# A change to a kernel

A Trainium2 kernel in raw Bass for eight cores. Each change is traced through the code before it is run; then its result is given, and at the end why.

## The inputs

From the reference program:

~~~python
kernel_name = 'mk_hybrid_d1_jaxref_r8_c9af60'
~~~

The reference program's inputs, by name, type and shape, before any split over the cores:

~~~text
L0_attn_a_hidden_states: float32 [8, 256, 128]
L0_attn_a_in_proj_w: float32 [512, 128]
L0_attn_a_conv_w: float32 [256, 1, 4]
L0_attn_a_conv_b: float32 [256]
L0_attn_a_A_log: float32 [4]
L0_attn_a_dt_w: float32 [4, 256]
L0_attn_a_dt_b: float32 [4]
L0_attn_a_B_w: float32 [256, 256]
L0_attn_a_C_w: float32 [256, 256]
L0_attn_a_D: float32 [4]
L0_attn_a_ln_w: float32 [256]
L0_attn_a_ln_b: float32 [256]
L0_attn_a_out_proj_w: float32 [128, 256]
L0_attn_b_W_DQ: float32 [64, 8]
L0_attn_b_W_UQ: float32 [8, 64]
L0_attn_b_W_DKV: float32 [128, 8]
L0_attn_b_W_UKV: float32 [16, 128]
L0_attn_b_W_QR: float32 [64, 8]
L0_attn_b_W_KR: float32 [64, 8]
L0_attn_b_W_O: float32 [8, 8]
L0_attn_b_q_norm_w: float32 [8]
L0_attn_b_k_norm_w: float32 [8]
L0_ffn_shared_w1: float32 [512, 128]
L0_ffn_shared_w2: float32 [128, 512]
L0_ffn_experts_w1: float32 [8, 512, 128]
L0_ffn_experts_w2: float32 [8, 128, 512]
L0_ffn_gate_w: float32 [8, 128]
~~~

## The kernel

This version passes the check below. Parts that the changes do not touch are left out, as marked.

~~~python
from contextlib import ExitStack
import numpy as np
import concourse.bass as bass
from concourse import mybir
F32 = mybir.dt.float32
F32R = mybir.dt.float32r
BF16 = mybir.dt.bfloat16
U32 = mybir.dt.uint32
I32 = mybir.dt.int32
ALU = mybir.AluOpType
ACT = mybir.ActivationFunctionType
AX = mybir.AxisListType
CORES = 8
P = 128
LN_EPS = 1e-5
RMS_EPS = 1.1920929e-07
MASKED = -1e30
def hybrid_kernel(nc, x, front_w, mamba_w, moe_w, latent_w, low_w, w_o_t, out):
    C, D = x.shape[1], x.shape[2]
    T = C * P
# ... lines 21 to 26 stand in the diff
    H = 16
    HD = D // H
    HG = 4
    NG = H // HG
    TILES = NG * C
    NSEC = 4
    SLOT = 32
    DEC = T + P
# ... lines 35 to 38 left out
    with ExitStack() as ctx:
        def sb(name, shape, dt=F32, stack=ctx):
            return stack.enter_context(nc.sbuf_tensor(name, shape, dt))
        def sem(name):
            return ctx.enter_context(nc.semaphore(name))
        PS = ctx.enter_context(nc.psum_tensor("PS", [P, 8, 512], F32))
        X = sb("X", [P, C, D])
        ident = sb("ident", [P, 2 * P])
# ... lines 47 to 49 left out
        xn = sb("xn", [P, C, D])
# ... lines 51 to 61 left out
        mamba_s = sb("mamba_s", [P, mamba_w.shape[1]])
        latent_s = sb("latent_s", [P, 3 * HD])
        low_s = sb("low_s", [64, 4 * HD])
        w_o_s = sb("w_o_s", [HD, HD])
# ... lines 66 to 69 left out
        w_in_s = field(front_s, 2 * DI)
        conv_w_s = field(front_s, KI * TAPS).rearrange("p (k t) -> p k t", k=KI)
        conv_b_s = field(front_s, KI)
        skip_s = field(front_s, KI)
        at[0] = 0
        dt_w_s = field(mamba_s, KI * NH).rearrange("p (k h) -> p k h", k=KI)
        bc_s = field(mamba_s, 2 * KI * DI)
        w_out_s = field(mamba_s, KI * D).rearrange("p (k n) -> p k n", k=KI)
        gate_w_s = field(mamba_s, NE)
        a_log_s, dt_b_s = (field(mamba_s, NH) for _ in range(2))
        ln_ws_s, ln_bs_s = (field(mamba_s, KI) for _ in range(2))
        qn_s, kn_s = (field(mamba_s, HD) for _ in range(2))
        small = sb("small", [HD, NSEC * HD])
        av = sb("av", [HD, HD])
# ... lines 84 to 105 left out
        mamba = ExitStack()
        raw = sb("raw", [P, 1 + NE, 2, HID], stack=mamba)
        xn_t = sb("xn_t", [P, TAPS - 1 + T], stack=mamba)
        w_tap = sb("w_tap", [P, TAPS, P], stack=mamba)
        conv_o = sb("conv_o", [P, T], stack=mamba)
        xs_t = sb("xs_t", [P, KI, T], stack=mamba)
        z_act = sb("z_act", [P, C, DI], stack=mamba)
        xdt = sb("xdt", [P, C, DI], stack=mamba)
        ea = sb("ea", [P, NH], stack=mamba)
        nabs, vp, u, lg, DT_s, la, AB = (sb(f"dt_{n}", [P, C, NH], stack=mamba)
                                         for n in ("nabs", "vp", "u", "lg", "DT", "la", "AB"))
# ... lines 117 to 122 stand in the diff
        dec = sb("dec", [P, NH, DEC], stack=mamba)
        mix = sb("mix", [P, NH, DEC], stack=mamba)
        yst = sb("yst", [P, C, 6], stack=mamba)
        ymv = sb("ymv", [P, C, 2], stack=mamba)
        ylg = sb("ylg", [P, C], stack=mamba)
        yrs = sb("yrs", [P, C], stack=mamba)
        gated = sb("gated", [P, C, DI], stack=mamba)
        g_t = sb("g_t", [P, C, DI], stack=mamba)
        mamba.close()
# ... lines 132 to 146 left out
        probs = sb("probs", [P, 3, HG, DEC], stack=attn)
# ... lines 148 to 151 left out
        s_x = sem("s_x"); s_front = sem("s_front"); s_mw = sem("s_mw"); s_aw = sem("s_aw"); s_out = sem("s_out")
        s_raw = [sem(f"s_raw{k}") for k in range(1 + NE)]
        s_hi_a = sem("s_hi_a"); s_w_lo = sem("s_w_lo")
        s_const = sem("s_const"); s_ident = sem("s_ident"); s_rep = sem("s_rep"); s_head_in = sem("s_head_in")
        s_mv = sem("s_mv"); s_ln_lg = sem("s_ln_lg"); s_rs = sem("s_rs"); s_xn = sem("s_xn")
        s_stats = sem("s_stats"); s_x1 = sem("s_x1")
        s_zero = sem("s_zero"); s_xn_ps = sem("s_xn_ps"); s_xnt_a = sem("s_xnt_a"); s_xnt_d = sem("s_xnt_d")
        s_xc_ps = sem("s_xc_ps"); s_z_ps = sem("s_z_ps");
# ... lines 160 to 172 stand in the diff
        m_xt_ps = sem("m_xt_ps"); m_xh = pair("m_xh"); m_xl = sem("m_xl"); m_xt = pair("m_xt")
        m_lg_ps = sem("m_lg_ps"); m_lg = pair("m_lg"); m_gap = pair("m_gap"); m_th = pair("m_th")
        m_gates = pair("m_gates"); m_gates_ps = sem("m_gates_ps"); m_gates_t = pair("m_gates_t")
        m_gates_d = pair("m_gates_d"); m_gb = [pair(f"m_gb{i}_") for i in range(2)]
        m_up = pair("m_up"); m_hi = pair("m_hi"); m_lo = pair("m_lo"); m_down = pair("m_down")
        m_gated = pair("m_gated"); m_acc = pair("m_acc"); m_acc_ps = pair("m_acc_ps"); m_res = pair("m_res")
        s_aw_ps = sem("s_aw_ps"); s_small = sem("s_small"); s_qrow = sem("s_qrow"); s_small2 = sem("s_small2")
        s_wrep = sem("s_wrep"); s_wall = sem("s_wall"); s_rowk = sem("s_rowk"); s_pads = sem("s_pads")
        s_xa_ps = sem("s_xa_ps"); s_xat = sem("s_xat"); s_qkvm_ps = sem("s_qkvm_ps"); s_sq = sem("s_sq"); s_kw = sem("s_kw")
        s_v = sem("s_v"); s_k2 = sem("s_k2"); s_q1 = sem("s_q1"); s_qhi = sem("s_qhi")
        s_qlo = sem("s_qlo"); s_khi = sem("s_khi"); s_klo = sem("s_klo"); s_kt_ps = sem("s_kt_ps"); s_qt_ps = sem("s_qt_ps")
        s_qt = sem("s_qt"); s_kz_a = sem("s_kz_a"); s_kz_d = sem("s_kz_d"); s_kt = sem("s_kt"); s_kz_p = sem("s_kz_p")
        s_seen = sem("s_seen"); s_m_ps = sem("s_m_ps"); s_max = sem("s_max")
        s_nm = sem("s_nm"); s_q2_ps = sem("s_q2_ps"); s_q2 = sem("s_q2"); s_e_ps = sem("s_e_ps"); s_exp = sem("s_exp")
        s_pv = sem("s_pv"); s_ot = sem("s_ot"); s_ot_d = sem("s_ot_d");
        s_ox = sem("s_ox"); s_or = sem("s_or"); s_div = sem("s_div")
        block = ctx.enter_context(nc.Block())
        EARLY = 4
        def rows(c):
            return slice(c * P, (c + 1) * P)
# ... lines 193 to 195 left out
            return (0, 6) if g < NG - 1 else (4, 2)
        def o_bank(g):
            return 7 if g < NG - 1 else 3
        def chunks(n):
            return [slice(0, 2 * T)] if n < UNITS - 1 else [slice(0, T), slice(T, 2 * T)]
        def whole(n, cols):
            return PS[:, n % RING, cols] if n < UNITS - 1 else h_last[:, cols]
# ... lines 203 to 211 stand in the diff
        picked = picks[:, 32:32 + C * NE].rearrange("p (c e) -> p c e", c=C)
        ln_rs = [PS[:, 3 - c, 511:512] for c in range(C)]
        turned = PS[:, 6:6 + C, 0:P]
        def projected(bank, n):
            return PS[:, bank:bank + n, :].rearrange("p i (c n) -> p (i c) n", c=C)[:, :, 0:NSEC * HG * HD]
        def section(b, s):
            n = HG * HD
            return projected(2 * b, 2)[:, :, s * n:(s + 1) * n].rearrange("p t (j e) -> p t j e", j=HG)
        def part(t, b):
            return t[:, TILES // 2 * b:TILES // 2 * (b + 1), :, :]
        def slots(pad, b, first, n):
            return part(pad, b)[:, :, :, first * HD:(first + n) * HD].rearrange("p t j (a e) -> p (t j) a e", a=n)
        def wide(t, b, n):
            return part(t, b).rearrange("p t j e -> p (t j) e").unsqueeze(2).broadcast_to((P, TILES // 2 * HG, n, HD))
        @block.sync
# ... lines 227 to 235 stand in the diff
                sp.wait_ge(m_gates_t[m], 1)
                sp.dma_start(gates_d[m], gates_t[:, :]).then_inc(m_gates_d[m], 16)
                sp.wait_ge(m_gates_d[m], 16)
                for i, (e0, e1) in enumerate(((0, 2), (2, NE))):
                    sp.dma_start(gates_b[:, e0:e1, :].rearrange("p e t -> p (e t)"),
                                 gates_d[m][C * e0:C * e1, :].rearrange("(o j) p -> o (j p)", o=1)
                                 .broadcast_to((P, (e1 - e0) * T))).then_inc(m_gb[i][m], 16)
            sp.wait_ge(m_res[1], 1)
            sp.dma_start(out[:, 0, :], X[:, 0, :]).then_inc(s_out, 16)
            sp.wait_ge(s_out, 16 * C)
        @block.gpsimd
        def _(pool):
# ... lines 248 to 251 left out
            def constants():
                pool.memset(ident[:, :], 0.0).then_inc(s_const, 1)
                pool.wait_ge(s_const, 1)
                pool.affine_select(out=ident[:, 0:P], in_=ident[:, 0:P], compare_op=ALU.not_equal, fill=1.0,
# ... lines 256 to 258 left out
                pool.tensor_copy(rep8[:, :, :], ident[0:HD, 0:HD].unsqueeze(1).broadcast_to((HD, H, HD))).then_inc(s_rep, 1)
# ... lines 260 to 269 left out
            def masks():
                pool.iota(iota_i[:, :], pattern=[[1, NE]], base=0, channel_multiplier=0).then_inc(s_const, 1)
                pool.wait_ge(s_const, 5)
                pool.wait_ge(s_zero, 3)
                pool.tensor_copy(iota[:, :], iota_i[:, :]).then_inc(s_const, 1)
                pool.affine_select(out=mask_ts[:, :, :], in_=mask_ts[:, :, :], compare_op=ALU.is_ge, fill=MASKED,
                                   base=0, pattern=[[0, 4], [-1, P]], channel_multiplier=1).then_inc(s_const, 1)
                pool.affine_select(out=mask_st[:, :, :], in_=mask_st[:, :, :], compare_op=ALU.is_ge, fill=MASKED,
                                   base=0, pattern=[[0, 4], [1, P]], channel_multiplier=-1).then_inc(s_const, 1)
                pool.tensor_copy(ident_b[:, :], ident[:, 0:P]).then_inc(s_const, 1)
            def mamba_weights():
# ... lines 281 to 288 stand in the diff
            def query_row():
                pool.wait_ge(s_small, 3)
                pool.tensor_tensor(small[:, 3 * HD:4 * HD], small[:, 3 * HD:4 * HD], qn_s[0:HD, :], ALU.mult).then_inc(s_qrow, 1)
            def attention_weights():
                pool.wait_ge(s_wrep, 1)
                pool.wait_ge(s_head_in, 2)
# ... lines 295 to 307 left out
            def late_keys():
                pool.wait_ge(s_pads, 6)
                pool.wait_ge(s_kt, 1)
                for j in range(HG):
                    lanes = slice(SLOT * j, SLOT * (j + 1))
                    pool.tensor_copy(k_z[lanes, NG - 1, j, :], k_t[lanes, 1, :]).then_inc(s_kz_p, 1)
            def hide_future(g):
                pairs = [[0, HG], [1, P]]
                for c, at_ in enumerate((0, T)):
                    pool.wait_ge(s_exp, 2 * g + c + 1)
                    pool.affine_select(out=probs[:, g % 3, :, at_:at_ + P], in_=probs[:, g % 3, :, at_:at_ + P],
# ... lines 319 to 331 stand in the diff
            attention_pads()
            late_keys()
            pool.wait_ge(s_kz_p, HG)
            for g in range(NG - 1):
                hide_future(g)
        @block.scalar
        def _(act):
            def both_logs():
                act.preload_act_table_set("natural_log_exp_and_others")
            def ln_root(n):
                for c in range(C):
                    act.wait_ge(s_mv, C * n + c + 1)
                    act.activation(ln_lg[:, c:c + 1], ln_mv[:, c, 1:2], ACT.Ln, bias=LN_EPS).then_inc(s_ln_lg, 1)
                    act.wait_ge(s_ln_lg, C * n + c + 1)
                    act.activation(ln_rs[c], ln_lg[:, c:c + 1], ACT.Exp, scale=-0.5).then_inc(s_rs, 1)
            def round_high(k, part):
                act.wait_ge(s_raw[k], 16)
                act.copy(w_hi[:, k, part, :], raw[:, k, part, :]).then_inc(s_hi_a, 1)
            def mamba_act():
# ... lines 351 to 354 left out
                act.wait_ge(s_xn_ps, 1)
                act.copy(xn_t[:, TAPS - 1:TAPS - 1 + P], PS[:, 0, 0:P]).then_inc(s_xnt_a, 1)
# ... lines 357 to 359 left out
                act.activation(xs_t[:, 0, :], PS[:, 2, 0:T], ACT.Silu, bias=conv_b_s[:, 0:1]).then_inc(s_xs, 1)
                act.wait_ge(s_tap, TAPS)
                act.activation(xs_t[:, 1, :], conv_o[:, :], ACT.Silu).then_inc(s_xs, 1)
# ... lines 363 to 366 left out
                act.activation(u[:, :, :], nabs[:, :, :], ACT.Exp).then_inc(s_u, 1)
                act.wait_ge(s_u, 1)
                act.activation(lg[:, :, :], u[:, :, :], ACT.Ln, bias=1.0).then_inc(s_lg, 1)
                act.wait_ge(s_mw, 16)
                act.activation(ea[:, :], a_log_s, ACT.Exp).then_inc(s_ea, 1)
                act.wait_ge(s_la, 1)
# ... lines 373 to 378 stand in the diff
                    act.copy(c_t[:, k, :], PS[:, (1, 7)[k], 0:T]).then_inc(s_ct, 1)
# ... lines 380 to 400 stand in the diff
                    round_high(EARLY, part)
                act.wait_ge(s_aw_ps, 3)
                act.copy(wa_rep[:, :], PS[:, 7, 0:NSEC * HD]).then_inc(s_wrep, 1)
                ln_root(1)
                act.preload_act_table(ACT.Silu)
            def moe_act(m):
# ... lines 407 to 418 left out
                act.copy(xt[:, :].rearrange("p (c t) -> p c t", c=C), turned).then_inc(m_xt[m], 1)
# ... lines 420 to 422 left out
                act.activation(th[:, :], gap[:, :], ACT.Tanh, scale=0.5).then_inc(m_th[m], 1)
# ... lines 424 to 427 left out
            def attn_act():
                both_logs()
                ln_root(2)
                for c in range(C):
                    act.wait_ge(s_xa_ps, c + 1)
                    act.copy(xa_t[:, rows(c)], turned[:, c, :]).then_inc(s_xat, 1)
                def squares(b):
                    act.wait_ge(s_qkvm_ps, b + 1)
                    act.activation(sq[:, 4 * b:4 * b + 4, :], projected(2 * b, 2)[:, :, 0:2 * HG * HD], ACT.Square,
                                   scale=HD ** -0.5).then_inc(s_sq, 1)
                def log(b):
                    act.wait_ge(s_ss, b + 1)
                    act.activation(part(ss, b), part(ss, b), ACT.Ln, bias=RMS_EPS).then_inc(s_sslg, 1)
                def root(b):
                    act.wait_ge(s_sslg, b + 1)
                    act.activation(part(ss, b), part(ss, b), ACT.Exp, scale=-0.5).then_inc(s_rr, 1)
                def key_high(b):
                    act.wait_ge(s_k2, b + 1)
                    act.copy(slots(k_pad, b, 0, 2).bitcast(F32R), wide(k2, b, 2)).then_inc(s_khi, 1)
                def query_high(b):
                    act.wait_ge(s_q1, b + 1)
                    act.copy(slots(q_pad, b, 0, 3)[:, :, 0:3:2, :].bitcast(F32R), wide(q1, b, 2)).then_inc(s_qhi, 1)
                def value_columns(b):
                    act.wait_ge(s_k2, b + 1)
                    act.copy(part(v_pad, b)[:, :, :, 0:HD], section(b, 2)).then_inc(s_v, 1)
                def turned_keys(g):
                    act.wait_ge(s_kt_ps, 1)
                    for j in range(HG // 2):
                        lanes = slice(SLOT * j, SLOT * (j + 1))
                        act.copy(k_z[lanes, g, j, :], PS[lanes, 4, g * T:(g + 1) * T]).then_inc(s_kz_a, 1)
                def turned_queries(g):
                    act.wait_ge(s_qt_ps, 1)
                    act.copy(q_t[:, 0, g, :], PS[:, 7, g * T:(g + 1) * T]).then_inc(s_qt, 1)
                def queries_out(g):
                    act.wait_ge(s_q2_ps, g + 1)
                    act.copy(q_t[:, 1, g, :], PS[:, 3, 0:T]).then_inc(s_q2, 1)
                def values_out(g):
                    act.wait_ge(s_pv, g + 1)
                    act.copy(o_t[:, g, :], PS[:, o_bank(g), 0:T]).then_inc(s_ot, 1)
# ... lines 467 to 484 left out
                act.copy(k_t[:, :, :], PS[:, 5, :].rearrange("p (g t) -> p g t", g=2)).then_inc(s_kt, 1)
                act.wait_ge(s_qt_ps, 2)
                act.copy(q_t[:, 0, 2:NG, :], PS[:, 3, :].rearrange("p (g t) -> p g t", g=2)).then_inc(s_qt, 1)
                act.wait_ge(s_kt, 1)
                for j in range(HG):
                    lanes = slice(SLOT * j, SLOT * (j + 1))
                    act.copy(k_z[lanes, 2, j, :], k_t[lanes, 0, :]).then_inc(s_kz_a, 1)
                for g in range(NG):
# ... lines 493 to 500 left out
                    act.activation(probs[:, g % 3, :, 0:T], PS[:, wide_:wide_ + 2, :].rearrange("p k (j t) -> p (k j) t", j=2),
                                   ACT.Exp).then_inc(s_exp, 1)
                    act.wait_ge(s_e_ps, 2 * g + 2)
                    act.activation(probs[:, g % 3, :, T:DEC], PS[:, narrow, :].rearrange("p (j t) -> p j t", j=HG),
                                   ACT.Exp).then_inc(s_exp, 1)
# ... lines 506 to 509 left out
            moe_act(1)
            act.wait_ge(m_res[1], C)
            act.dma_start(out[:, 1, :], X[:, 1, :]).then_inc(s_out, 16)
        @block.tensor
        def _(pe):
            eye = ident[:, 0:P]
            def keep_clock(n, bank):
# ... lines 517 to 534 stand in the diff
                pe.wait_ge(s_zero, 4)
                for t in range(TAPS):
                    pe.wait_ge(s_w_tap, t // (TAPS // 2) + 1)
                    mm = pe.matmul(PS[:, 2, 0:T], w_tap[:, t, :], xn_t[:, t:t + T], start=t == 0, stop=t == TAPS - 1)
                mm.then_inc(s_xc_ps, 1)
                for c in range(C):
                    first = TAPS - 1 + c * P
# ... lines 542 to 560 stand in the diff
                                     start=k == 0 and place == 0, stop=k == KI - 1 and (place == 1 or bank > 0))
                def turned_decays(half):
                    for h in (2 * half, 2 * half + 1):
                        for c in range(C):
                            at_ = (h % 2) * T + c * P
                            mm = pe.transpose(PS[:, 2 + half, at_:at_ + P], AB[:, c, h:h + 1].broadcast_to((P, P)), eye)
                    mm.then_inc(s_ab_ps, 1)
                project(0, 0, 0, 0, 0)
                project(0, 0, 0, 0, 1)
                project(0, 0, 1, 1, 0)
                project(0, 0, 1, 1, 1).then_inc(s_b_ps, 1)
                pe.wait_ge(s_ab, 1)
                turned_decays(0)
                project(1, 1, 0, 0, 0)
# ... lines 575 to 580 stand in the diff
                pe.wait_ge(s_bt, 1)
                lanes = [slice(HP * i, HP * (i + 1)) for i in range(2)]
                for k in range(KI):
                    pe.wait_ge(s_ct, k + 1)
                    for i in range(2):
                        pe.matmul(PS[:, 4 + 2 * k + i, 0:T], b_t[lanes[i], k, 0:P], c_t[lanes[i], k, :], start=True, stop=True)
                    for i in range(2):
                        pe.matmul(PS[:, 4 + 2 * k + i, T:DEC], b_t[lanes[i], k, P:T], c_t[lanes[i], k, P:T],
                                  start=True, stop=True).then_inc(s_g_ps, 1)
                pe.wait_ge(s_skip, KI)
# ... lines 591 to 638 stand in the diff
                    mm.then_inc(s_o_ps, 1)
                pe.wait_ge(s_small2, 1)
                pe.wait_ge(s_qrow, 1)
                pe.wait_ge(s_rep, 1)
                pe.matmul(PS[:, 7, 0:NSEC * HD], rep8[:, :, :].rearrange("e h f -> e (h f)"), small[:, :],
                          start=True, stop=True).then_inc(s_aw_ps, 1)
                keep_clock(6, 1)
            def moe_pe(m):
                def turn_rows():
                    if m == 0:
                        pe.wait_ge(s_wrep, 1)
                    for c in range(C):
                        pe.wait_ge(s_xn, C * (1 + 2 * m) + c + 1)
                        pe.transpose(turned[:, c, :], xn[:, c, :], eye).then_inc(m_xt_ps, 1)
# ... lines 653 to 690 left out
                def logits_of_rows():
                    pe.wait_ge(m_xt[m], 1)
                    for c in range(C):
                        mm = pe.matmul(PS[:, 7, c * NE:(c + 1) * NE], xt[:, rows(c)], gate_w_s, start=True, stop=True)
# ... lines 695 to 709 left out
                for n in range(UNITS):
                    if n == 3:
                        pe.wait_ge(m_lg[m], 1)
                        pe.wait_ge(m_gates[m], 1)
                        pe.transpose(PS[0:C * NE, 7, 0:P], gates[:, :, :].rearrange("p e c -> p (e c)"),
                                     eye).then_inc(m_gates_ps, 1)
# ... lines 716 to 719 left out
                for c in range(C):
                    pe.matmul(PS[:, 6 + c, 0:P], acc[:, rows(c)], eye, start=True, stop=False)
                for c in range(C):
                    pe.wait_ge(m_gated[m], NE + c + 1)
                    pe.matmul(PS[:, 6 + c, 0:P], gy[:, NE % 2, rows(c)], eye, start=False, stop=True).then_inc(m_acc_ps[m], 1)
            def attn_pe():
                keep_clock(9, 0)
                for c in range(C):
                    pe.wait_ge(s_xn, C * 2 + c + 1)
                    pe.transpose(turned[:, c, :], xn[:, c, :], eye).then_inc(s_xa_ps, 1)
                pe.wait_ge(s_wall, 1)
                for half in range(2):
                    for c in range(C):
                        pe.wait_ge(s_xat, c + 1)
                        for i in (2 * half, 2 * half + 1):
                            strip = slice(i * SLOT, (i + 1) * SLOT)
                            mm = pe.matmul(PS[:, i, c * 2 * P:c * 2 * P + NSEC * HG * HD], xa_t[strip, rows(c)],
                                           w_all[strip, :, :, :].rearrange("p s j e -> p (s j e)"), start=True, stop=True)
                    mm.then_inc(s_qkvm_ps, 1)
                keep_clock(11, 5)
                def turn_pad(pad, bank, at_, g):
                    for c in range(C):
                        mm = pe.transpose(PS[:, bank, at_ + c * P:at_ + (c + 1) * P],
                                          pad[:, C * g + c, :, :].rearrange("p j s -> p (j s)"), eye)
# ... lines 744 to 771 left out
                def second_maxima(g):
                    wide = m_banks(g)[0]
                    for b in range(2):
                        both = PS[:, wide + b, :].rearrange("p (j t) -> p j t", j=2)
                        for c in range(C):
                            mm = pe.matmul(both[:, :, rows(c)], q_t[:, 0, g, P:T], k_z[:, g, 2 * b:2 * b + 2, rows(c)],
# ... lines 778 to 813 left out
                def values(g):
                    if 0 < g < NG - 1:
                        pe.wait_ge(s_ot, g)
                    for c in range(C):
# ... lines 818 to 821 left out
                        for j in range(HG):
                            strip = slice(SLOT * j, SLOT * (j + 1))
# ... lines 824 to 839 left out
                keep_clock(3, 5)
# ... lines 841 to 869 left out
                for half in range(2):
                    for i in range(2):
# ... lines 872 to 876 left out
                        for c in range(C):
                            mm = pe.transpose(PS[:, 4 * half + c, i * P:(i + 1) * P], o_t[:, g, rows(c)], eye)
                    mm.then_inc(s_or, 1)
                keep_clock(12, 6)
# ... lines 881 to 885 left out
        def _(dve):
# ... lines 887 to 890 left out
            def normalise(n):
                for c in range(C):
                    dve.wait_ge(s_rs, C * n + c + 1)
                    dve.scalar_tensor_tensor(xn[:, c, :], X[:, c, :], ln_mv[:, c, 0:1], ln_rs[c].broadcast_to((P, D)),
                                             ALU.subtract, ALU.mult).then_inc(s_xn, 1)
            def convolution():
                dve.wait_ge(s_xc_ps, 1)
                dve.tensor_scalar(conv_o[:, :], PS[:, 3, 0:T], conv_w_s[:, 1, TAPS - 1:TAPS], conv_b_s[:, 1:2],
                                  ALU.mult, ALU.add).then_inc(s_tap, 1)
                for delay in range(1, TAPS):
                    dve.wait_ge(s_tap, delay)
                    dve.scalar_tensor_tensor(conv_o[:, delay:T], PS[:, 3, 0:T - delay],
                                             conv_w_s[:, 1, TAPS - 1 - delay:TAPS - delay], conv_o[:, delay:T],
                                             ALU.mult, ALU.add).then_inc(s_tap, 1)
            def step_sizes():
                dve.wait_ge(s_v_ps, 1)
                dve.tensor_tensor(v, v_raw, dt_b_s.unsqueeze(1).broadcast_to((P, C, NH)), ALU.add)
# ... lines 908 to 914 left out
                dve.scalar_tensor_tensor(e_w, w, -1.0, u[:, :, :], ALU.add, ALU.subtract)
                dve.drain()
                dve.tensor_tensor(r_w, vp[:, :, :], e_w, ALU.subtract)
                dve.wait_ge(s_lg, 1)
                dve.drain()
                dve.tensor_tensor(DT, lg[:, :, :], r_w, ALU.add)
                dve.wait_ge(s_ea, 1)
                dve.drain()
                dve.tensor_tensor(la[:, :, :], DT, ea[:, :].unsqueeze(1).broadcast_to((P, C, NH)), ALU.mult).then_inc(s_la, 1)
# ... lines 924 to 930 stand in the diff
            def decays():
                def decay(h):
                    dve.wait_ge(s_ab_ps, h // 2 + 1)
                    a = PS[:, 2 + h // 2, (h % 2) * T:(h % 2 + 1) * T]
                    dve.tensor_tensor_scan(dec[:, h, 0:T], a, ident[:, :], 0.0, ALU.mult, ALU.add)
                    dve.tensor_tensor_scan(dec[:, h, T:DEC], a[:, P:T], ident[:, 0:P], 0.0, ALU.mult, ALU.add).then_inc(s_dec, 1)
                def weigh(h):
                    dve.wait_ge(s_dec, h + 1)
                    dve.wait_ge(s_g_ps, h + 1)
                    dve.tensor_tensor(mix[:, h, :], dec[:, h, :], PS[:, 4 + h, 0:DEC], ALU.mult).then_inc(s_mix, 1)
                for h in range(NH - 1):
                    decay(h)
                weigh(0)
                decay(NH - 1)
                for h in range(1, NH):
                    weigh(h)
            def gate_rows():
# ... lines 948 to 960 stand in the diff
                dve.memset(mask_st[:, :, :], 0.0).then_inc(s_zero, 1)
                dve.memset(xn_t[:, 0:TAPS - 1], 0.0).then_inc(s_zero, 1)
                dve.wait_ge(s_x, 2 * 16)
                for c in range(C):
                    tile_stats(0, c)
                normalise(0)
                def tap_weights(first):
# ... lines 968 to 979 stand in the diff
                                         kn_s.unsqueeze(1).broadcast_to((P, HG, HD)), ALU.mult, ALU.mult).then_inc(s_rowk, 1)
                step_sizes()
                decays()
                gate_rows()
# ... lines 984 to 996 stand in the diff
                normalise(1 + 2 * m)
                for c in range(C):
                    dve.wait_ge(m_xt_ps, C * m + c + 1)
                    dve.tensor_copy(XH[:, rows(c)], turned[:, c, :]).then_inc(m_xh[m], 1)
                dve.wait_ge(m_xh[m], C)
                dve.tensor_tensor(XL[:, :].rearrange("p (c t) -> p c t", c=C), turned,
                                  XH[:, :].rearrange("p (c t) -> p c t", c=C).bitcast(F32), ALU.subtract).then_inc(m_xl, 1)
                def low(n):
# ... lines 1005 to 1055 left out
                low(0)
                best()
                low(1)
                pick_experts()
                low(2)
                gate_rows()
                low(3)
# ... lines 1063 to 1065 left out
                for n in range(4, UNITS):
# ... lines 1067 to 1070 left out
                    low(n)
# ... lines 1072 to 1076 left out
                for c in range(C):
                    dve.tensor_tensor(gy[:, NE % 2, rows(c)], gates_b[:, NE - 1, rows(c)], PS[:, down_bank(NE), rows(c)],
# ... lines 1079 to 1086 left out
            def attn_dve():
# ... lines 1088 to 1116 left out
                def turned_keys(g):
                    dve.wait_ge(s_kt_ps, 1)
                    for j in range(HG // 2, HG):
                        lanes = slice(SLOT * j, SLOT * (j + 1))
# ... lines 1121 to 1162 left out
                def added(half):
                    dve.wait_ge(s_div, 2 * half + 2)
                    own = X[:, :, half * H // 2 * HD:(half + 1) * H // 2 * HD]
                    dve.tensor_tensor(own, own, o_r[:, half].rearrange("p c h e -> p c (h e)"), ALU.add).then_inc(s_ox, 1)
# ... lines 1167 to 1179 left out
def kernel(**inputs):
# ... lines 1181 to 1192 left out
    shared = dict(
# ... lines 1194 to 1196 left out
        mamba_w=np.concatenate([on_partitions(a["dt_w"].T), on_partitions(a["B_w"].T), on_partitions(a["C_w"].T),
# ... lines 1198 to 1209 left out
    args = [nc.dram_tensor(k, in_maps[0][k].shape, F32, kind="ExternalInput").ap()
            for k in ("x", "front_w", "mamba_w", "moe_w", "latent_w", "low_w", "w_o_t")]
# ... lines 1212 to 1215 left out
~~~

## The check

Each version is built for the chip and then run in the instruction-level simulator with its race detector on. The run must end, and the outputs must be finite and agree with the reference within bounds. A version can fail by a data race, a semaphore race, a deadlock, NaN or inf, wrong values, a read of memory that it has not written, or a refusal by the build. The simulator fills memory that was never written with NaN and refuses most reads of bytes that still belong to an earlier tile. The race detector takes semaphore waits and drains, with what follows from them, as order. Queue order serves between TensorE's matmuls and transposes, except in the row-tile case below; on another engine it does not order a compute instruction's write after an earlier compute instruction's read, whatever the distance. It also counts as data races, when nothing orders them, two engines on one PSUM bank and 32-partition quadrant, reads included; two matmuls from different row tiles of one tiling mode into one bank and quadrant; and two Pool instructions in which different Q7 cores both read or both write the same 16 partitions, the cores being counted from each operand's start partition. A wait on an engine's compute instruction covers its earlier compute instructions. Most reads of SBUF or PSUM bytes last written under another tensor's name are refused, padding included.

## Change 1, to the kernel above

~~~diff
--- before.py
+++ after.py
@@ -21,6 +21,7 @@
     KI, NH, TAPS = 2, 4, 4
     DI = KI * P
     HP = DI // NH
+    HEAD = HP + NH
     NE = moe_w.shape[0] - 1
     HID = moe_w.shape[3]
     HALF = HID // 2
@@ -117,6 +118,7 @@
         b_t = sb("b_t", [P, KI, T], stack=mamba)
         c_t = sb("c_t", [P, KI, T], stack=mamba)
         skip_d = sb("skip_d", [P, KI, P], stack=mamba)
+        turn_w = sb("turn_w", [P, 2 * HEAD], stack=mamba)
         wo_w = sb("wo_w", [P, KI, D], stack=mamba)
         wo_b = sb("wo_b", [P, KI, D], stack=mamba)
         z_t = sb("z_t", [P, C, DI], stack=mamba)
@@ -160,13 +162,13 @@
         s_tap_row = sem("s_tap_row"); s_w_tap = sem("s_w_tap"); s_tap = sem("s_tap")
         s_z = sem("s_z"); s_zt_ps = sem("s_zt_ps"); s_zt = sem("s_zt"); s_wo = sem("s_wo");
         s_skip = sem("s_skip"); s_v_ps = sem("s_v_ps")
-        s_xs = sem("s_xs"); s_ea = sem("s_ea")
+        s_turn_w = sem("s_turn_w"); s_xs = sem("s_xs"); s_ea = sem("s_ea")
         s_nabs = sem("s_nabs"); s_u = sem("s_u"); s_lg = sem("s_lg")
         s_la = sem("s_la"); s_ab = sem("s_ab"); s_b_ps = sem("s_b_ps"); s_c_ps = sem("s_c_ps"); s_xr_ps = sem("s_xr_ps")
         s_bt = sem("s_bt"); s_ct = sem("s_ct"); s_xdt = sem("s_xdt")
         s_ab_ps = sem("s_ab_ps"); s_dec = sem("s_dec"); s_g_ps = sem("s_g_ps"); s_mix = sem("s_mix")
         s_y_ps = sem("s_y_ps"); s_yst = sem("s_yst"); s_ymv = sem("s_ymv"); s_ylg = sem("s_ylg"); s_yrs = sem("s_yrs")
-        s_ob_ps = sem("s_ob_ps"); s_gated = sem("s_gated"); s_gt_ps = sem("s_gt_ps"); s_gt = sem("s_gt"); s_o_ps = sem("s_o_ps")
+        s_ob_ps = sem("s_ob_ps"); s_gated = sem("s_gated"); s_gt_ps = sem("s_gt_ps"); s_gt = sem("s_gt"); s_gt_d = sem("s_gt_d"); s_o_ps = sem("s_o_ps")
         s_ss = sem("s_ss"); s_sslg = sem("s_sslg"); s_rr = sem("s_rr")
         def pair(name):
             return [sem(f"{name}{m}") for m in range(2)]
@@ -203,9 +205,11 @@
         DOWN_BANKS = (4, 6, 7, 5)
         def down_bank(e):
             return DOWN_BANKS[e % len(DOWN_BANKS)]
-        x_rows = PS[:, 5:5 + C, 0:KI * P]
-        v, w, e_w, r_w, DT, v_raw = (PS[:, 3, T + C * NH * i:T + C * NH * (i + 1)].rearrange("p (c h) -> p c h", c=C)
-                                     for i in range(6))
+        x_and_steps = PS[:, 5:5 + C, 0:NH * HEAD]
+        x_rows = x_and_steps.rearrange("p c (h e) -> p c h e", h=NH)[:, :, :, 0:HP]
+        v_raw = x_and_steps[:, :, 2 * HEAD - NH:2 * HEAD]
+        v, w, e_w, r_w, DT = (PS[:, 3, T + C * NH * i:T + C * NH * (i + 1)].rearrange("p (c h) -> p c h", c=C)
+                              for i in range(5))
         tap_rows = PS[:, 4, :].rearrange("p (t n) -> p t n", t=TAPS)
         picks = PS[:, 5, 384:512]
         top_s, top_if, top_p = (picks[:, 4 * i:4 * (i + 1)].rearrange("p (a b) -> p a b", a=2) for i in range(3))
@@ -227,9 +231,9 @@
         def _(sp):
             sp.dma_start(X[0:P // 2, :, :], x[0:P // 2]).then_inc(s_x, 16)
             sp.dma_start(front_s[0:P // 2, :], front_w[0:P // 2]).then_inc(s_front, 16)
-            sp.dma_start(mamba_s[:, :], mamba_w).then_inc(s_mw, 16)
             for dst, src in ((latent_s, latent_w), (low_s, low_w), (w_o_s, w_o_t)):
                 sp.dma_start(dst[:, :], src).then_inc(s_aw, 16)
+            sp.dma_start(mamba_s[:, :], mamba_w).then_inc(s_mw, 16)
             for k in range(1 + NE):
                 sp.dma_start(raw[:, k, :, :], moe_w[k]).then_inc(s_raw[k], 16)
             for m in range(2):
@@ -281,8 +285,14 @@
                 pool.wait_ge(s_front, 2 * 16)
                 for k in range(KI):
                     pool.tensor_scalar(skip_d[:, k, :], ident[:, 0:P], skip_s[:, k:k + 1], None, ALU.mult).then_inc(s_skip, 1)
+            def turning_weights():
+                pool.memset(turn_w[:, :], 0.0).then_inc(s_turn_w, 1)
+                pool.wait_ge(s_turn_w, 1)
+                pool.tensor_copy(turn_w[:, 0:HP], ident[:, 0:HP]).then_inc(s_turn_w, 1)
+                pool.tensor_copy(turn_w[:, HEAD:HEAD + HP], ident[:, HP:P]).then_inc(s_turn_w, 1)
             def output_weights():
                 pool.wait_ge(s_mw, 16)
+                pool.tensor_copy(turn_w[:, 2 * HEAD - NH:2 * HEAD], dt_w_s[:, 0, :]).then_inc(s_turn_w, 1)
                 for t, by in ((wo_b, ln_bs_s), (wo_w, ln_ws_s)):
                     for k in range(KI):
                         pool.tensor_scalar(t[:, k, :], w_out_s[:, k, :], by[:, k:k + 1], None, ALU.mult).then_inc(s_wo, 1)
@@ -319,13 +329,14 @@
                                        compare_op=ALU.is_ge, fill=0.0, base=0, pattern=pairs,
                                        channel_multiplier=-1).then_inc(s_seen, 1)
             constants()
+            turning_weights()
             mamba_weights()
             masks()
             output_weights()
             for k in range(1 + NE):
                 for part in range(2):
                     take_low(k, part)
-                if k == 3:
+                if k == 1:
                     query_row()
                 if k == NE - 1:
                     attention_weights()
@@ -373,6 +384,10 @@
                 act.activation(AB[:, :, :], la[:, :, :], ACT.Exp, scale=-1.0).then_inc(s_ab, 1)
                 act.wait_ge(s_b_ps, 1)
                 act.copy(b_t[:, :, :], PS[:, 0, :].rearrange("p (q t) -> p q t", q=KI)).then_inc(s_bt, 1)
+                act.wait_ge(s_aw_ps, 1)
+                act.copy(av[:, :], PS[0:HD, 7, 4 * HD:5 * HD]).then_inc(s_small, 1)
+                act.mul(small[:, 3 * HD:4 * HD], PS[0:HD, 7, 3 * HD:4 * HD], HD ** -0.5).then_inc(s_small, 1)
+                act.copy(small[:, 0:2 * HD], PS[0:HD, 7, 0:2 * HD]).then_inc(s_small, 1)
                 for k in range(KI):
                     round_high(0, k)
                     act.wait_ge(s_c_ps, k + 1)
@@ -380,21 +395,17 @@
                 for k in range(1, EARLY):
                     for part in range(2):
                         round_high(k, part)
-                for c in range(C):
+                def turned_gate(c):
                     act.wait_ge(s_zt_ps, c + 1)
                     act.copy(z_t[:, c, :], PS[:, 5 + c, 0:DI]).then_inc(s_zt, 1)
-                act.wait_ge(s_aw_ps, 1)
-                act.copy(av[:, :], PS[0:HD, 7, 4 * HD:5 * HD]).then_inc(s_small, 1)
-                act.mul(small[:, 3 * HD:4 * HD], PS[0:HD, 7, 3 * HD:4 * HD], HD ** -0.5).then_inc(s_small, 1)
-                act.copy(small[:, 0:2 * HD], PS[0:HD, 7, 0:2 * HD]).then_inc(s_small, 1)
-                for c in range(C):
-                    act.wait_ge(s_ymv, c + 1)
-                    act.activation(ylg[:, c:c + 1], ymv[:, c, 1:2], ACT.Ln, bias=LN_EPS).then_inc(s_ylg, 1)
-                    act.wait_ge(s_ylg, c + 1)
-                    act.activation(yrs[:, c:c + 1], ylg[:, c:c + 1], ACT.Exp, scale=-0.5).then_inc(s_yrs, 1)
-                for c in range(C):
-                    act.wait_ge(s_gt_ps, c + 1)
-                    act.copy(g_t[:, c, :], PS[:, 2 + c, 0:DI]).then_inc(s_gt, 1)
+                turned_gate(0)
+                act.wait_ge(s_gt_ps, 1)
+                act.copy(g_t[:, 0, :], PS[:, 2, 0:DI]).then_inc(s_gt, 1)
+                turned_gate(1)
+                act.wait_ge(s_ymv, C)
+                act.activation(ylg[:, :], ymv[:, :, 1], ACT.Ln, bias=LN_EPS).then_inc(s_ylg, 1)
+                act.wait_ge(s_ylg, 1)
+                act.activation(yrs[:, :], ylg[:, :], ACT.Exp, scale=-0.5).then_inc(s_yrs, 1)
                 act.wait_ge(s_aw_ps, 2)
                 act.copy(small[:, 2 * HD:3 * HD], PS[0:HD, 7, 5 * HD:6 * HD]).then_inc(s_small2, 1)
                 for part in range(2):
@@ -517,18 +528,14 @@
                 for _ in range(n):
                     pe.matmul(PS[:, bank, :], still[:, 0:P], still[:, :], start=True, stop=True)
             def mamba_pe():
-                pe.wait_ge(s_zero, 1)
-                keep_clock(9, 7)
                 pe.wait_ge(s_ident, 1)
+                for c in range(C):
+                    pe.wait_ge(s_xn, c + 1)
+                    pe.transpose(PS[:, c, 0:P], xn[:, c, :], eye).then_inc(s_xn_ps, 1)
                 pe.wait_ge(s_front, 2 * 16)
                 for t in range(TAPS):
                     mm = pe.transpose(tap_rows[:, t, :], conv_w_s[:, 0, t:t + 1].broadcast_to((P, P)), eye)
                 mm.then_inc(s_tap_row, 1)
-                keep_clock(2, 7)
-                for c in range(C):
-                    pe.wait_ge(s_xn, c + 1)
-                    pe.transpose(PS[:, c, 0:P], xn[:, c, :], eye).then_inc(s_xn_ps, 1)
-                keep_clock(1, 7)
                 pe.wait_ge(s_xnt_a, 1)
                 pe.wait_ge(s_xnt_d, 1)
                 pe.matmul(PS[:, 3, 0:T], w_in_s[:, P:2 * P], xn_t[:, TAPS - 1:], start=True, stop=True).then_inc(s_xc_ps, 1)
@@ -542,19 +549,26 @@
                     mm = pe.matmul(PS[:, 4, c * DI:(c + 1) * DI], xn_t[:, first:first + P], w_in_s[:, DI:2 * DI],
                                    start=True, stop=True)
                 mm.then_inc(s_z_ps, 1)
-                def rows_of_x(k):
-                    for c in range(C):
-                        mm = pe.transpose(x_rows[:, c, k * P:(k + 1) * P], xs_t[:, k, rows(c)], eye)
-                    return mm
-                pe.wait_ge(s_mw, 16)
+                def attention_products():
+                    pe.wait_ge(s_aw, 16 * 3)
+                    low = [low_s[:, i * HD:(i + 1) * HD] for i in range(4)]
+                    dkv, uk, uv = (latent_s[:, i * HD:(i + 1) * HD] for i in range(3))
+                    for i, a, b in ((0, low[0], low[1]), (1, dkv, uk), (3, low[3], low[2]), (4, uv, dkv)):
+                        mm = pe.matmul(PS[0:HD, 7, i * HD:(i + 1) * HD], a, b, start=True, stop=True)
+                    mm.then_inc(s_aw_ps, 1)
+                attention_products()
+                pe.wait_ge(s_turn_w, 4)
+                pe.wait_ge(s_xs, 1)
+                for c in range(C):
+                    pe.matmul(x_and_steps[:, c, 0:2 * HEAD], xs_t[:, 0, rows(c)], turn_w[:, :], start=True, stop=False)
                 pe.wait_ge(s_xs, 2)
                 for c in range(C):
-                    for k in range(KI):
-                        mm = pe.matmul(v_raw[:, c, :], xs_t[:, k, rows(c)], dt_w_s[:, k, :], start=c == 0 and k == 0,
-                                       stop=c == C - 1 and k == KI - 1)
+                    mm = pe.matmul(v_raw[:, c, :], xs_t[:, 1, rows(c)], dt_w_s[:, 1, :], start=False, stop=True)
                 mm.then_inc(s_v_ps, 1)
-                rows_of_x(0)
-                rows_of_x(1).then_inc(s_xr_ps, 1)
+                for c in range(C):
+                    mm = pe.matmul(x_and_steps[:, c, 2 * HEAD:4 * HEAD - NH], xs_t[:, 1, rows(c)], turn_w[:, 0:2 * HEAD - NH],
+                                   start=True, stop=True)
+                mm.then_inc(s_xr_ps, 1)
                 def project(bank, weights, n, place, k):
                     first = (weights * KI + k) * DI + n * P
                     return pe.matmul(PS[:, bank, place * T:(place + 1) * T], bc_s[:, first:first + P], xs_t[:, k, :],
@@ -575,6 +589,7 @@
                 project(1, 1, 0, 0, 1).then_inc(s_c_ps, 1)
                 pe.wait_ge(s_xdt, 1)
                 turned_decays(1)
+                pe.wait_ge(s_small, 3)
                 project(7, 1, 1, 0, 0)
                 project(7, 1, 1, 0, 1).then_inc(s_c_ps, 1)
                 pe.wait_ge(s_z, 1)
@@ -591,48 +606,48 @@
                 for c in range(C):
                     for k in range(KI):
                         pe.matmul(PS[:, c, k * P:(k + 1) * P], xs_t[:, k, rows(c)], skip_d[:, k, :], start=k == 0, stop=False)
-                def attention_products():
-                    pe.wait_ge(s_aw, 16 * 3)
-                    low = [low_s[:, i * HD:(i + 1) * HD] for i in range(4)]
-                    dkv, uk, uv = (latent_s[:, i * HD:(i + 1) * HD] for i in range(3))
-                    for i, a, b in ((0, low[0], low[1]), (1, dkv, uk), (3, low[3], low[2]), (4, uv, dkv)):
-                        mm = pe.matmul(PS[0:HD, 7, i * HD:(i + 1) * HD], a, b, start=True, stop=True)
-                    mm.then_inc(s_aw_ps, 1)
-                for h in range(NH):
+                def y_first(h):
                     pe.wait_ge(s_mix, h + 1)
-                    last = h == NH - 1
                     own = slice(h * HP, (h + 1) * HP)
-                    m0 = pe.matmul(PS[:, 0, own], mix[:, h, 0:P], xdt[:, 0, own], start=False, stop=last)
-                    if last:
-                        m0.then_inc(s_y_ps, 1)
+                    return pe.matmul(PS[:, 0, own], mix[:, h, 0:P], xdt[:, 0, own], start=False, stop=h == NH - 1)
+                def y_second(h):
+                    own = slice(h * HP, (h + 1) * HP)
                     pe.matmul(PS[:, 1, own], mix[:, h, P:T], xdt[:, 0, own], start=False, stop=False)
-                    m1 = pe.matmul(PS[:, 1, own], mix[:, h, T:DEC], xdt[:, 1, own], start=False, stop=last)
-                m1.then_inc(s_y_ps, 1)
-                for c in range(C):
+                    return pe.matmul(PS[:, 1, own], mix[:, h, T:DEC], xdt[:, 1, own], start=False, stop=h == NH - 1)
+                y_first(0)
+                y_second(0)
+                y_first(1)
+                y_second(1)
+                y_first(2)
+                y_first(3).then_inc(s_y_ps, 1)
+                y_second(2)
+                y_second(3).then_inc(s_y_ps, 1)
+                def turned_gate(c):
                     for k in range(KI):
                         mm = pe.transpose(PS[:, 5 + c, k * P:(k + 1) * P], z_act[:, c, k * P:(k + 1) * P], eye)
                     mm.then_inc(s_zt_ps, 1)
-                attention_products()
                 def norm_biases(c):
                     pe.wait_ge(s_zt, c + 1)
                     for k in range(KI):
                         mm = pe.matmul(PS[:, 4, c * D:(c + 1) * D], z_t[:, c, k * P:(k + 1) * P], wo_b[:, k, :],
                                        start=k == 0, stop=k == KI - 1)
                     mm.then_inc(s_ob_ps, 1)
-                keep_clock(2, 3)
-                pe.wait_ge(s_wo, KI)
-                norm_biases(0)
-                for c in range(C):
+                def turned_rows(c):
                     pe.wait_ge(s_gated, c + 1)
                     for k in range(KI):
                         mm = pe.transpose(PS[:, 2 + c, k * P:(k + 1) * P], gated[:, c, k * P:(k + 1) * P], eye)
                     mm.then_inc(s_gt_ps, 1)
+                turned_gate(0)
+                turned_rows(0)
+                turned_gate(1)
+                pe.wait_ge(s_wo, KI)
+                norm_biases(0)
+                pe.matmul(PS[0:HD, 7, 5 * HD:6 * HD], av[:, :], w_o_s[:, :], start=True, stop=True).then_inc(s_aw_ps, 1)
+                turned_rows(1)
                 norm_biases(1)
-                pe.wait_ge(s_small, 3)
-                pe.matmul(PS[0:HD, 7, 5 * HD:6 * HD], av[:, :], w_o_s[:, :], start=True, stop=True).then_inc(s_aw_ps, 1)
                 pe.wait_ge(s_wo, 2 * KI)
                 for c in range(C):
-                    pe.wait_ge(s_gt, c + 1)
+                    pe.wait_ge((s_gt, s_gt_d)[c], 1)
                     for k in range(KI):
                         mm = pe.matmul(PS[:, 5 + c, 0:D], g_t[:, c, k * P:(k + 1) * P], wo_w[:, k, :],
                                        start=k == 0, stop=k == KI - 1)
@@ -924,7 +939,7 @@
                 dve.tensor_copy(DT_s[:, :, :], DT)
                 dve.drain()
                 dve.wait_ge(s_xr_ps, 1)
-                dve.tensor_tensor(heads(xdt[:, :, :]), heads(x_rows),
+                dve.tensor_tensor(heads(xdt[:, :, :]), x_rows,
                                   DT_s[:, :, :].unsqueeze(3).broadcast_to((P, C, NH, HP)), ALU.mult).then_inc(s_xdt, 1)
             def heads(t):
                 return t.rearrange("p c (h e) -> p c h e", h=NH)
@@ -948,13 +963,13 @@
                 for c in range(C):
                     dve.wait_ge(s_y_ps, c + 1)
                     dve.bn_stats(yst[:, c, :], PS[:, c, 0:DI]).then_inc(s_yst, 1)
-                for c in range(C):
                     dve.wait_ge(s_yst, c + 1)
                     dve.bn_aggr(ymv[:, c, :], yst[:, c, :]).then_inc(s_ymv, 1)
-                for c in range(C):
                     dve.wait_ge(s_ymv, c + 1)
                     dve.scalar_tensor_tensor(gated[:, c, :], PS[:, c, 0:DI], ymv[:, c, 0:1], z_act[:, c, :],
                                              ALU.subtract, ALU.mult).then_inc(s_gated, 1)
+                dve.wait_ge(s_gt_ps, C)
+                dve.tensor_copy(g_t[:, 1, :], PS[:, 3, 0:DI]).then_inc(s_gt_d, 1)
             def mamba_dve():
                 dve.memset(still[:, :], 0.0).then_inc(s_zero, 1)
                 dve.memset(mask_ts[:, :, :], 0.0).then_inc(s_zero, 1)
@@ -968,12 +983,12 @@
                     own = slice(first, first + TAPS // 2)
                     dve.tensor_tensor(w_tap[:, own, :], w_in_s[:, 0:P].unsqueeze(1).broadcast_to((P, TAPS // 2, P)),
                                       tap_rows[:, own, :], ALU.mult).then_inc(s_w_tap, 1)
+                dve.wait_ge(s_xn_ps, 2)
+                dve.tensor_copy(xn_t[:, TAPS - 1 + P:], PS[:, 1, 0:P]).then_inc(s_xnt_d, 1)
                 dve.wait_ge(s_front, 2 * 16)
                 dve.wait_ge(s_tap_row, 1)
-                tap_weights(0)
-                dve.wait_ge(s_xn_ps, 2)
-                dve.tensor_copy(xn_t[:, TAPS - 1 + P:], PS[:, 1, 0:P]).then_inc(s_xnt_d, 1)
-                tap_weights(TAPS // 2)
+                for first in (0, TAPS // 2):
+                    tap_weights(first)
                 convolution()
                 dve.wait_ge(s_mw, 16)
                 dve.scalar_tensor_tensor(row_k[:, :, :], qn_s.unsqueeze(1).broadcast_to((P, HG, HD)), HD ** -0.5,
@@ -984,13 +999,12 @@
                 dve.wait_ge(s_ob_ps, C)
                 dve.tensor_tensor(X[:, :, :], X[:, :, :], PS[:, 4, 0:C * D].rearrange("p (c n) -> p c n", c=C),
                                   ALU.add).then_inc(s_x1, 1)
-                dve.wait_ge(s_yrs, C)
+                dve.wait_ge(s_yrs, 1)
                 dve.wait_ge(s_x1, 1)
                 for c in range(C):
                     dve.wait_ge(s_o_ps, c + 1)
                     dve.scalar_tensor_tensor(X[:, c, :], PS[:, 5 + c, 0:D], yrs[:, c:c + 1], X[:, c, :],
                                              ALU.mult, ALU.add).then_inc(s_x1, 1)
-                for c in range(C):
                     dve.wait_ge(s_x1, c + 2)
                     tile_stats(1, c)
             def moe_dve(m):
~~~

### Trace

1. Hunks in order.
- `HEAD = HP + NH` = 64 + 4 = 68.
- New SBUF tensor `turn_w`, [128, 136] fp32, 544 bytes per partition, on the `mamba` stack.
- New semaphores `s_turn_w` and `s_gt_d`.
- `x_and_steps` = PS banks 5 and 6, columns 0:272. `x_rows` is a strided view of it. `v_raw` leaves bank 3 for columns 132:136 of banks 5 and 6. `v, w, e_w, r_w, DT` stay in bank 3.
- The `mamba_s` DMA goes after the three attention weight DMAs.
- Pool gains `turning_weights`, a `dt_w_s` copy, and an earlier `query_row`.
- ScalarE: the `small`/`av` copies move up, the gate turning is split, `ylg`/`yrs` become one instruction each, and `g_t[:, 1]` moves to VectorE.
- TensorE: clock-keeping is dropped, transposes of `xn` come first, `attention_products` moves up, x is turned by matmuls with `turn_w`, and the y, gate and bias work is reordered.
- VectorE: `x_rows` operand, `gate_rows` per c, `xn_t` copy before the tap weights, `s_yrs` count 1, fused tail loop.

2. Layout of `x_and_steps`. Heads start at columns 0, 68, 136, 204. The first matmul writes 0:136 from `turn_w[:, :]`: identity 0:64 at 0:64, zeros at 64:68, identity 64:128 at 68:132, `dt_w` of k=0 at 132:136. The last matmul writes `2 * HEAD:4 * HEAD - NH` = 136:268, width 132, from `turn_w[:, 0:132]`. Shapes agree, and each output fits one bank.

3. Does `start=False` on `v_raw` add correctly? The earlier `start=True` matmul in each bank set the bits for columns 0:136, and the k=1 matmul adds at 132:136. The later `start=True` at 136:268 clears bits, not data, so the sum survives. The values are right.

4. Who writes `turn_w` before TensorE reads it? The memset gives `s_turn_w` 1, the two identity copies 2 and 3, and the `dt_w` copy after `pool.wait_ge(s_mw, 16)` gives 4. `pe.wait_ge(s_turn_w, 4)` covers all four, and through Pool's wait also `mamba_s`, so dropping TensorE's own `s_mw` wait leaves `dt_w_s` and `bc_s` ordered. The wait on `ident` inside `constants` is partly left out.

5. Who else uses banks 5 and 6 around the new matmuls? TensorE runs, for c = 0, 1, `pe.matmul(v_raw[:, c, :], ...)`, then `mm.then_inc(s_v_ps, 1)`, and directly afterwards `pe.matmul(x_and_steps[:, c, 2 * HEAD:4 * HEAD - NH], ..., start=True, stop=True)` for c = 0, 1. Between increment and writes no wait is printed, and the diff covers these lines in full.

VectorE in `step_sizes` does `dve.wait_ge(s_v_ps, 1)` and then `dve.tensor_tensor(v, v_raw, dt_b_s...)`, which reads banks 5 and 6 on all 128 partitions. Could another wait order that read after the second matmuls? The wait on `s_xr_ps` stands later, before the `xdt` multiply, behind the whole step-size chain. `s_v_ps` covers TensorE instructions up to the `v_raw` matmul and nothing after it.

Could TensorE be held until the read finishes? Its next wait on this path is `pe.wait_ge(s_ab, 1)`, after the x matmuls and the B projections. So the VectorE read of bank 5 (and 6) and the TensorE write of the same bank, all four quadrants, are unordered. The Trainium skill's PSUM page says such a pair collides on the same bank × quadrant even at disjoint columns, and the check counts it as a data race.

6. Was this so before? `v_raw` was in bank 3 and x rows in banks 5 and 6, so the read of `v_raw` and the x writes were in different banks. The move of `v_raw` creates the conflict.

7. Remaining TensorE order. `attention_products` writes bank 7 earlier, ScalarE copies it out with three `s_small` increments, and `pe.wait_ge(s_small, 3)` stands before `project(7, ...)`. That closes the overlap. `project(7, 1, 1, 0, 0)` starts its own group.

8. y reordering. `y_first(3)` is the last write of bank 0 and gives `s_y_ps` 1. `y_second(2)` and `y_second(3)` then write bank 1 only, while `bn_stats` reads bank 0. The read of bank 1 waits for `s_y_ps` 2. No conflict arises here.

9. Gate turning. `turned_gate(c)` writes bank 5 + c after `s_mix` reached 4, so VectorE has finished reading banks 4 to 7. `turned_rows` writes banks 2 and 3, whose scans precede the same `s_mix`. The final product into bank 5 + c follows `norm_biases`, which waits `s_zt` c + 1, so ScalarE's read is over.

10. Is there a deadlock? ScalarE: `turned_gate(0)`, `s_gt_ps` 1, `turned_gate(1)`. TensorE: `turned_gate(0)`, `turned_rows(0)`, `turned_gate(1)`, `norm_biases(0)`, which needs `s_zt` 1. VectorE's wait `s_gt_ps` 2 needs `turned_rows(1)`, which needs `s_gated` 2, issued before that wait. `query_row` at k = 1 needs `s_small` 3, which depends on TensorE's early product and ScalarE after `s_b_ps`; Pool has by then released `s_turn_w` 4. No cycle shows.

11. Counts. `yrs` is one Exp giving `s_yrs` 1, and VectorE waits 1. `ymv[:, :, 1]` is guarded by `s_ymv` C. `g_t` halves use `s_gt` 1 and `s_gt_d` 1, selected per c. These are consistent.

12. Weighing. The values look right and no hang shows. The fault is VectorE's read of `v_raw` in banks 5 and 6 beside TensorE's unguarded writes of columns 136:268 in the same banks. It is unordered on every schedule and is met early, in the step-size stage. The forecast is a data race reported on PSUM bank 5 or 6.

Verdict before the run: it fails with a data race (chance of passing: 4 in 100).

### Result

The version failed with a data race.

~~~text
PsumBankConflict: PSUM bank conflict (core 0): DVE READ(PS) and the earlier PE WRITE(PS) both use PSUM bank 5, partitions 0-31, and nothing orders them: the earlier instruction is PE instruction #22 and engine DVE is only synchronized with PE instructions through #21.
Prior Instruction I-603 :  PE Matmult out=[dt.float32@PS_set+2696:[[4096, 128], [1, 132]]] in=[dt.float32@turn_w_set:[[136, 128], [1, 132]], dt.float32@xs_t_set+256:[[512, 128], [1, 128]]] start_tensor_calc=True stop_tensor_calc=True tile_size=(128, 128) tile_position=(0, 0) 
Current Instruction I-1563 : DVE TensorTensor wait:S[s_v_ps]>=1 out=[dt.float32@PS_set+1792:[[4096, 128], [1, 8]]] in=[dt.float32@PS_set+2692:[[4096, 128], [512, 2], [1, 4]], dt.float32@mamba_s_set+1300:[[1324, 128], [0, 2], [1, 4]]] op=AluOpType.add 
~~~

## Trying a fix

Step 5 found this. The message's DVE read is `v_raw` (I-1563, offset 2692, banks 5 and 6), and its PE write is the 132-column x matmul (I-603, offset 2696, PE instruction #22); `s_v_ps` covers only through #21. VectorE must wait for `s_xr_ps` before reading.

~~~diff
--- before.py
+++ after.py
@@ -919,5 +919,5 @@
                                              ALU.mult, ALU.add).then_inc(s_tap, 1)
             def step_sizes():
-                dve.wait_ge(s_v_ps, 1)
+                dve.wait_ge(s_xr_ps, 1)
                 dve.tensor_tensor(v, v_raw, dt_b_s.unsqueeze(1).broadcast_to((P, C, NH)), ALU.add)
                 dve.drain()
~~~

The count of `s_xr_ps` comes from the last x matmul, so it covers the writes to banks 5 and 6 and the earlier `v_raw` sums. Those matmuls wait for nothing from the step sizes, so no cycle arises, and TensorE rewrites bank 5 only after `s_xdt`. The main risk left is `turn_w` shifting later `mamba` tensors under left-out tensors that reuse their bytes. A pass is likelier than not. Chance of passing: 83 in 100.

The patched version passed the check.

The run confirms the missing order: VectorE now starts the step sizes after the last x matmul. The pass is the simulator's alone, as the patched version was not run on a chip. This cures the fault and keeps the change, but gives up the overlap of the first add with the x matmuls. A separate bank for `v_raw` would keep it, but would undo the merged matmul, whose one output holds both x columns and the first part of `v_raw` and so must lie in one bank. The forecast's risk from shifted tensors guessed at left-out lines; the pass shows no such fault.

## Why change 1 failed

The rule is the check's own, and the Trainium skill's PSUM page agrees. Two engines on one PSUM bank and 32-partition quadrant need an order, even at disjoint columns.

Before the change, separate banks protected these lines: `v_raw` was in bank 3 and the x rows were in banks 5 and 6.

A chip is exposed too. If the accesses overlap, that page says `PSUM_COLLISION` is raised and colliding reads mostly return wrong data.

The trace in hindsight. Step 5 decided it, by asking what `s_v_ps` leaves uncovered. Step 6 holds. Step 1 overstates one thing: four `keep_clock` calls are removed from `mamba_pe`, but `keep_clock(6, 1)` stays.

The patched version keeps the `turn_w` layout, the accumulation into `v_raw`, the early `attention_products`, the reordered y products and gate turning, and the `s_gt_d` split. Its pass therefore bears out steps 2 to 4 and 7 to 11 in the simulator, including the `ident` wait that step 4 found partly in left-out lines. No second fault showed.

To carry over. When a change moves a small PSUM result into a bank that TensorE goes on filling, check that the reader's semaphore is raised after the last write to that bank in the quadrants being read, or that later writes there wait for the read; disjoint columns do not help.
